# A change to a kernel

A Trainium2 kernel in raw Bass. Each change is traced through the code before it is run; then its result is given, and at the end why.

## The inputs

The reference program's inputs, by name, type and shape:

~~~text
x: float32 [512, 512]
src: int32 [16384]
dst: int32 [16384]
edge_type_4: int32 [16384]
edge_weight: float32 [16384]
L0_gnn_W: float32 [512, 512]
L0_gnn_b: float32 [512]
L0_gnn_diffusion_weights: float32 [4]
L1_gnn_W_self: float32 [512, 512]
L1_gnn_b_self: float32 [512]
L1_gnn_W_rel: float32 [4, 512, 512]
L1_gnn_b_rel: float32 [4, 512]
L1_gnn_ln1_g: float32 [512]
L1_gnn_ln1_b: float32 [512]
L1_gnn_ln2_g: float32 [512]
L1_gnn_ln2_b: float32 [512]
L1_gnn_W_ffn1: float32 [512, 1024]
L1_gnn_b_ffn1: float32 [1024]
L1_gnn_W_ffn2: float32 [1024, 512]
L1_gnn_b_ffn2: float32 [512]
L2_gnn_weight: float32 [512, 512]
L2_gnn_bias: float32 [512]
L3_gnn_Wl1: float32 [512, 512]
L3_gnn_bl1: float32 [512]
L3_gnn_Wr1: float32 [512, 512]
L3_gnn_Wl2: float32 [512, 512]
L3_gnn_bl2: float32 [512]
L3_gnn_Wr2: float32 [512, 512]
~~~

## The kernel

This version passes the check below. Parts that the changes do not touch are left out, as marked.

~~~python
from contextlib import ExitStack
import concourse.bass as bass
from concourse import mybir
F32 = mybir.dt.float32
F32R = mybir.dt.float32r
BF16 = mybir.dt.bfloat16
F16 = mybir.dt.float16
I32 = mybir.dt.int32
ALU = mybir.AluOpType
ACT = mybir.ActivationFunctionType
AX = mybir.AxisListType
PE, DVE = mybir.EngineType.PE, mybir.EngineType.DVE
P = 128
N = 512
D = 512
E = 16384
R = 4
NT = N // P
KT = D // P
CH = E // P
V = 3
WD = P // (V * R + 1)
NW = -(-N // WD)
WC = 4
WK = R * WD
WM = V * WK + WD
OUT_R = R + 1
GROUP = 4
UNROLL = 2 * GROUP
RING = UNROLL
LAST = NW - 1
LEAD = CH // 8
PACE = (CH - LEAD) // LAST
F1 = 2 * D
GT = F1 // P
EPS = 1e-5
HOPS = 3
assert N == D and WM <= P and LAST % UNROLL == 0 and LEAD + PACE * LAST == CH and E % P == 0
def gnn_program(nc, x_in, src_in, dst_in, typ_in, wgt_in, w0_in, b0_in, dw_in, wself_in, bself_in, wrel_in, brel_in,
                g1_in, be1_in, g2_in, be2_in, wf1_in, bf1_in, wf2_in, bf2_in, w2_in, b2_in,
                wl1_in, bl1_in, wr1_in, wl2_in, bl2_in, wr2_in, out):
    with ExitStack() as keep:
        def sem(name):
            return keep.enter_context(nc.semaphore(name))
        def sb(name, shape, dt):
            return keep.enter_context(nc.sbuf_tensor(name, shape, dt))
        wall = sb("wall", [P, OUT_R, NT, N], F32)
        x = sb("x", [P, NT, D], F32)
        ident = sb("ident", [P, P], F32)
        ones = sb("ones", [P, P], F32)
        psum = [keep.enter_context(nc.psum_tensor(f"bank{i}", [P, 512], F32)) for i in range(8)]
        eye = sb("eye", [P, 2 * N - P], F32)
        eps = sb("eps", [P, 1], F32)
        slow_flag = sb("slow_flag", [P, 1], I32)
        def load_flag(engine, kind):
            return engine.to_reg(nc.values_load_multi_w_load_instructions(
                slow_flag[0:1, 0:1], [kind], min_val=0, max_val=1,
                skip_runtime_bounds_check_because="the chip writes 0 or 1")[1][0])
# ... lines 59 to 63 left out
def build_matrices(nc, sem, wall, x, ident, ones, eye, eps, slow_flag, load_flag, psum, x_in, src_in, dst_in, typ_in,
                   wgt_in, w0_in, b0_in):
    with ExitStack() as ctx:
        def sb(name, shape, dt):
            return ctx.enter_context(nc.sbuf_tensor(name, shape, dt))
        src_hot = sb("src_hot", [P, CH, N], BF16)
        win = sb("win", [P, RING, WC, WM], BF16)
        key_hot = sb("key_hot", [P, RING, WC, WK], BF16)
        z_sb = sb("z_sb", [P, GROUP, N], F32)
        key_iota = sb("key_iota", [P, R, N], F16)
        key_t = sb("key_t", [P, CH], F32)
        src_t = sb("src_t", [P, CH], F32)
        dst_t = sb("dst_t", [P, CH], F32)
        parts = sb("parts", [P, CH, V], F32)
        win_lo = sb("win_lo", [P, NW], F32)
        next_dst_i = sb("next_dst_i", [P, 1], I32)
        next_dst = sb("next_dst", [P, 1], F32)
        viol = sb("viol", [P, 4], F32)
        first_chunk = sb("first_chunk", [P, NW], I32)
        b0 = sb("b0", [P, D], F32)
        whole = wall[:].rearrange("p r t n -> p (r t n)")
        room = [whole[:, i * OUT_R * N:(i + 1) * OUT_R * N] for i in range(NT)]
        key_iota_i = room[0][:, 0:R * N].bitcast(I32)
        h_t = z_sb
        w0 = room[2][:, 0:KT * D].rearrange("p (k n) -> p k n", k=KT)
        h = room[3][:, 0:NT * D].rearrange("p (t n) -> p t n", t=NT)
        taken = [0]
        def small(*shape):
            size = 1
            for n in shape:
                size *= n
            ap = room[1][:, taken[0]:taken[0] + size]
            taken[0] += size
            return ap.rearrange("p (a b) -> p a b", a=shape[0]) if len(shape) == 2 else ap
        e_int = small(3, P).bitcast(I32)
        e_wgt = small(P)
        e_f32 = small(3, P)
        wgt_t = small(CH)
        rest = small(2, CH)
        part_b = small(V, CH // 2).bitcast(BF16)
        chunk_cmp = small(2, NW)
        disorder = small(P)
        span = small(3, NW)
        stats = small(NT, 6)
        mean_var = small(NT, 2)
        std, rstd, shift = small(NT), small(NT), small(NT)
        slow_src, slow_key, zeros = src_hot[:, 0, :], src_hot[:, 1:2 + V, :], src_hot[:, 2 + V, :]
        dst_loaded, src_loaded, typ_loaded, wgt_loaded = (sem(f"{n}_loaded") for n in ("dst", "src", "typ", "wgt"))
        x_loaded = [sem(f"x{t}_loaded") for t in range(NT)]
        w0_loaded, b0_loaded = sem("w0_loaded"), sem("b0_loaded")
        next_set, next_loaded = sem("next_set"), sem("next_loaded")
        const_set, const_ready = sem("const_set"), sem("const_ready")
        iota_ready, eye_set = sem("iota_ready"), sem("eye_set")
        edges_ready, edges_t_ready = sem("edges_ready"), sem("edges_t_ready")
        cmp_ready, cmp_sum_ready, plan_ready = sem("cmp_ready"), sem("cmp_sum_ready"), sem("plan_ready")
        chain_sem = sem("build_chain")
        var_ready, std_ready, shift_ready, h_ready = sem("var0_ready"), sem("std0_ready"), sem("shift0_ready"), sem("h0_ready")
        t_ready, t_out, proj_ready, proj_out = sem("h0_t_ready"), sem("h0_t_out"), sem("proj_ready"), sem("proj_out")
        proj_biased, counts_t_ready = sem("proj_biased"), sem("counts_t_ready")
        hot_ready, key_hot_ready, dst_hot_ready, win_ready = (
            sem("hot_ready"), sem("key_hot_ready"), sem("dst_hot_ready"), sem("win_ready"))
        z_ready, z_copied, z_t_ready, summed, counted = (
            sem("z_ready"), sem("z_copied"), sem("z_t_ready"), sem("summed"), sem("counted"))
        slow_free, slow_ready, slow_sum, slow_out = sem("slow_free"), sem("slow_ready"), sem("slow_sum"), sem("slow_out")
        slow_cnt, slow_cnt_out, slow_zero = sem("slow_cnt"), sem("slow_cnt_out"), sem("slow_zero")
        z_bank = proj_bank = psum[0:4]
        z_t_bank = psum[4:8]
        t_bank, edge_bank, cmp_bank = psum[4:6], psum[6], psum[7]
        chunked = "(c e) -> c e"
        def load_starts(kind, w, n):
            return nc.values_load_multi_w_load_instructions(
                first_chunk[0:1, bass.ds(w, n)], [kind], min_val=0, max_val=CH - WC,
                skip_runtime_bounds_check_because="clamped to that on the chip")[1]
        def columns(w):
            return slice(N - WD, N) if w is LAST else bass.ds(w * WD, WD)
        block = ctx.enter_context(nc.Block())
        @block.sync
        def _(sp):
            sp.dma_start(e_int[:, 0, :], dst_in.rearrange(chunked, e=P)).then_inc(dst_loaded, 16)
            for t in range(NT):
                sp.dma_start(x[:, t, :], x_in[t * P:(t + 1) * P, :]).then_inc(x_loaded[t], 16)
            sp.dma_start(w0, w0_in.rearrange("(k p) n -> p k n", p=P)).then_inc(w0_loaded, 16)
        @block.gpsimd
        def _(pool):
            pool.memset(next_dst_i[:], N).then_inc(next_set, 1)
            pool.memset(ident[:], 0.0).then_inc(const_set, 1)
            pool.memset(ones[:], 1.0).then_inc(const_ready, 1)
            pool.memset(eps[:], EPS).then_inc(const_ready, 1)
            pool.iota(win_lo[:], pattern=[[WD, NW]], base=0, channel_multiplier=0,
                      allow_small_or_imprecise_dtypes=True).then_inc(const_set, 1)
            pool.wait_ge(const_set, 2)
            pool.memset(win_lo[:, LAST:NW], float(N - WD)).then_inc(const_ready, 1)
            pool.affine_select(out=ident[:], in_=ident[:], compare_op=ALU.not_equal, fill=1.0, base=0,
                               pattern=[[-1, P]], channel_multiplier=1).then_inc(const_ready, 1)
            pool.iota(key_iota_i, pattern=[[1, R * N]], base=0, channel_multiplier=0).then_inc(iota_ready, 1)
            pool.wait_ge(iota_ready, 1)
            pool.tensor_copy(key_iota[:].rearrange("p r n -> p (r n)"), key_iota_i).then_inc(iota_ready, 1)
            pool.dma_start(b0[:], b0_in.partition_broadcast(P)).then_inc(b0_loaded, 16)
            pool.memset(eye[:], 0.0).then_inc(eye_set, 1)
            pool.wait_ge(eye_set, 1)
            pool.affine_select(out=eye[:], in_=eye[:], compare_op=ALU.not_equal, fill=1.0, base=N - P,
                               pattern=[[-1, 2 * N - P]], channel_multiplier=1).then_inc(eye_set, 1)
            pool.wait_ge(plan_ready, 2)
            slow = load_flag(pool, mybir.EngineType.Pool)
            def weigh(w, n):
                starts = load_starts(mybir.EngineType.Pool, w, n)
                for j in range(n):
                    pool.wait_ge(key_hot_ready, w + j + 1)
                    pool.wait_ge(dst_hot_ready, w + j + 1)
                    hot = key_hot[:, j, :, :].unsqueeze(2).broadcast_to([P, WC, V, WK])
                    wgt = parts[:, bass.ds(starts[j], WC), :].unsqueeze(3).broadcast_to([P, WC, V, WK])
                    pool.tensor_tensor(win[:, j, :, 0:V * WK].rearrange("p c (v k) -> p c v k", v=V), hot, wgt, ALU.mult)\
                        .then_inc(win_ready, 1)
            with pool.If_eq(slow, 0):
                weigh(0, UNROLL)
                with pool.Fori(1, LAST // UNROLL) as i:
                    weigh(i * UNROLL, UNROLL)
                weigh(LAST, 1)
            pool.wait_ge(b0_loaded, 16)
            for m in range(NT):
                pool.wait_ge(proj_out, m + 1)
                pool.tensor_tensor(x[:, m, :], x[:, m, :], b0[:], ALU.add).then_inc(proj_biased, 1)
        @block.scalar
        def _(act):
            act.dma_start(e_int[:, 1, :], src_in.rearrange(chunked, e=P)).then_inc(src_loaded, 16)
            act.dma_start(e_int[:, 2, :], typ_in.rearrange(chunked, e=P)).then_inc(typ_loaded, 16)
            act.wait_ge(next_set, 1)
            act.dma_start(next_dst_i[0:CH - 1, :], dst_in.rearrange(chunked, e=P)[1:CH, 0:1],
                          allow_slow_non_contiguous=True).then_inc(next_loaded, 16)
            act.dma_start(e_wgt, wgt_in.rearrange(chunked, e=P)).then_inc(wgt_loaded, 16)
            act.wait_ge(const_ready, 4)
            def empty(t):
                act.wait_ge(t_ready, t + 1)
                act.activation(h_t[:, :, t * P:(t + 1) * P], t_bank[t % 2][:].rearrange("p (k n) -> p k n", k=KT),
                               ACT.Copy).then_inc(t_out, 1)
            for t in range(NT):
                act.wait_ge(var_ready, t + 1)
                act.activation(std[:, t:t + 1], mean_var[:, t, 1:2], ACT.Sqrt, bias=eps[:]).then_inc(std_ready, 1)
                act.wait_ge(shift_ready, t + 1)
                act.activation(h[:, t, :], x[:, t, :], ACT.Relu, bias=shift[:, t:t + 1], scale=rstd[:, t:t + 1])\
                    .then_inc(h_ready, 1)
                if t > 0:
                    empty(t - 1)
            empty(NT - 1)
            for m in range(NT):
                act.wait_ge(proj_ready, m + 1)
                act.activation(x[:, m, :], proj_bank[m][:], ACT.Copy).then_inc(proj_out, 1)
            act.wait_ge(plan_ready, 2)
            slow = load_flag(act, mybir.EngineType.Activation)
            def copy_sums(first, w, k):
                act.wait_ge(z_ready, w + 1)
                if not first:
                    act.wait_ge(z_t_ready, w - GROUP + 1)
                act.activation(z_sb[0:WM, k, :], z_bank[k][0:WM, :], ACT.Copy).then_inc(z_copied, 1)
            def copy_counts(w, k):
                act.wait_ge(summed, w + 1)
                got = z_t_bank[k][:, NT * V * WK:NT * WM].rearrange("p (t d) -> p t d", t=NT)
                act.activation(wall[:, R, :, columns(w)], got, ACT.Copy).then_inc(counted, 1)
            def pass_of_windows(first, i):
                for side in range(2):
                    w0 = i * UNROLL + side * GROUP
                    if not first:
                        for k in range(GROUP):
                            copy_counts(w0 - 2 * GROUP + k, k)
                    for k in range(GROUP):
                        copy_sums(first and side == 0, w0 + k, k)
            with act.If_eq(slow, 0):
                pass_of_windows(True, 0)
                with act.Fori(1, LAST // UNROLL) as i:
                    pass_of_windows(False, i)
                for k in range(GROUP):
                    copy_counts(LAST - 2 * GROUP + k, k)
                copy_sums(False, LAST, 0)
                for k in range(GROUP):
                    copy_counts(LAST - GROUP + k, k)
                act.wait_ge(counted, LAST)
                copy_counts(LAST, 0)
        @block.vector
        def _(dve):
            links = [0]
            def link(ins):
                links[0] += 1
                ins.then_inc(chain_sem, 1)
                dve.wait_ge(chain_sem, links[0])
            dve.wait_ge(dst_loaded, 16)
            dve.tensor_copy(e_f32[:, 0, :], e_int[:, 0, :]).then_inc(edges_ready, 1)
            dve.wait_ge(src_loaded, 16)
            dve.tensor_copy(e_f32[:, 1, :], e_int[:, 1, :]).then_inc(edges_ready, 1)
            dve.wait_ge(typ_loaded, 16)
            dve.scalar_tensor_tensor(e_f32[:, 2, :], e_int[:, 2, :], float(N), e_int[:, 0, :], ALU.mult, ALU.add)\
                .then_inc(edges_ready, 1)
            dve.wait_ge(edges_ready, 1)
            dve.wait_ge(const_ready, 3)
            dve.tensor_scalar(chunk_cmp[:, 0, :], win_lo[:], e_f32[:, 0, P - 1:P], None, ALU.is_gt).then_inc(cmp_ready, 1)
            link(dve.tensor_scalar(span[:, 0, :], win_lo[:], float(WD), None, ALU.add))
            dve.tensor_scalar(chunk_cmp[:, 1, :], span[:, 0, :], e_f32[:, 0, 0:1], None, ALU.is_gt).then_inc(cmp_ready, 1)
            dve.wait_ge(next_loaded, 16)
            link(dve.tensor_copy(next_dst[:], next_dst_i[:]))
            dve.tensor_tensor(viol[:, 1:2], e_f32[:, 0, P - 1:P], next_dst[:], ALU.is_gt).then_inc(cmp_ready, 1)
            link(dve.tensor_tensor(disorder[:, 0:P - 1], e_f32[:, 0, 0:P - 1], e_f32[:, 0, 1:P], ALU.is_gt))
            dve.tensor_reduce(viol[:, 0:1], disorder[:, 0:P - 1], AX.X, ALU.add).then_inc(cmp_ready, 1)
            def scale_and_shift(t):
                dve.wait_ge(std_ready, t + 1)
                link(dve.reciprocal(rstd[:, t:t + 1], std[:, t:t + 1]))
                dve.tensor_scalar(shift[:, t:t + 1], mean_var[:, t, 0:1], rstd[:, t:t + 1], -1.0, ALU.mult, ALU.mult)\
                    .then_inc(shift_ready, 1)
            for t in range(NT):
                dve.wait_ge(x_loaded[t], 16)
                link(dve.bn_stats(stats[:, t, :], x[:, t, :]))
                dve.bn_aggr(mean_var[:, t, :], stats[:, t, :]).then_inc(var_ready, 1)
                if t > 0:
                    scale_and_shift(t - 1)
            scale_and_shift(NT - 1)
            dve.wait_ge(edges_t_ready, 4)
            dve.tensor_copy(src_t[:], edge_bank[:, 0:P]).then_inc(edges_ready, 1)
            dve.tensor_copy(key_t[:], edge_bank[:, P:2 * P]).then_inc(edges_ready, 1)
            dve.tensor_copy(dst_t[:], edge_bank[:, 3 * P:4 * P]).then_inc(edges_ready, 1)
            link(dve.tensor_copy(wgt_t, edge_bank[:, 2 * P:3 * P]))
            link(dve.tensor_copy(part_b[:, 0, :], wgt_t))
            link(dve.tensor_tensor(rest[:, 0, :], wgt_t, part_b[:, 0, :], ALU.subtract))
            link(dve.tensor_copy(part_b[:, 1, :], rest[:, 0, :]))
            link(dve.tensor_tensor(rest[:, 1, :], rest[:, 0, :], part_b[:, 1, :], ALU.subtract))
            link(dve.tensor_copy(part_b[:, 2, :], rest[:, 1, :]))
            link(dve.tensor_copy(parts[:].rearrange("p c v -> p v c"), part_b))
            dve.wait_ge(cmp_sum_ready, 1)
            link(dve.tensor_scalar(span[:, 0, :], cmp_bank[:, 0:NW], float(CH - WC), None, ALU.min))
            dve.tensor_copy(first_chunk[:], span[:, 0, :]).then_inc(plan_ready, 1)
            link(dve.scalar_tensor_tensor(span[:, 2, :], win_lo[:], -float(PACE) / WD, span[:, 0, :], ALU.mult, ALU.add))
            link(dve.tensor_tensor(span[:, 1, :], cmp_bank[:, NW:2 * NW], span[:, 0, :], ALU.subtract))
            link(dve.scalar_tensor_tensor(span[:, 2, :], span[:, 2, :], float(LEAD + PACE - 2 * WC), span[:, 1, :],
                                          ALU.subtract, ALU.max))
            link(dve.tensor_scalar(span[:, 2, :], span[:, 2, :], float(WC), None, ALU.is_gt))
            link(dve.tensor_reduce(viol[:, 2:3], span[:, 2, :], AX.X, ALU.add))
            link(dve.tensor_copy(viol[:, 3:4], cmp_bank[:, 2 * NW:2 * NW + 1]))
            link(dve.tensor_tensor(span[:, 1, 0:1], viol[:, 2:3], viol[:, 3:4], ALU.add))
            dve.tensor_scalar(slow_flag[:], span[:, 1, 0:1], 0.0, None, ALU.is_gt).then_inc(plan_ready, 1)
            dve.wait_ge(plan_ready, 2)
            slow = load_flag(dve, DVE)
            dve.wait_ge(iota_ready, 2)
            dve.wait_ge(edges_ready, 6)
            def source_hot(n):
                dve.tensor_scalar(src_hot[:, bass.ds(n, 1), :].squeeze(1), key_iota[:, 0, :], src_t[:, bass.ds(n, 1)], None,
                                  ALU.is_equal).then_inc(hot_ready, 1)
            def window(first, w, place, start):
                if w is not LAST:
                    for c in range(PACE):
                        source_hot(w * PACE + LEAD + c)
                if not first:
                    dve.wait_ge(z_ready, w - RING + 1)
                here = bass.ds(start, WC)
                key = key_t[:, here].unsqueeze(2).unsqueeze(3).broadcast_to([P, WC, R, WD])
                want = key_iota[:, :, columns(w)].unsqueeze(1).broadcast_to([P, WC, R, WD])
                dve.tensor_tensor(key_hot[:, place, :, :].rearrange("p c (r d) -> p c r d", r=R), key, want, ALU.is_equal)\
                    .then_inc(key_hot_ready, 1)
                dst = dst_t[:, here].unsqueeze(2).broadcast_to([P, WC, WD])
                want = key_iota[:, 0, columns(w)].unsqueeze(1).broadcast_to([P, WC, WD])
                dve.tensor_tensor(win[:, place, :, V * WK:WM], dst, want, ALU.is_equal).then_inc(dst_hot_ready, 1)
            def sum_parts(w, k):
                dve.wait_ge(z_t_ready, w + 1)
                got = z_t_bank[k][:, 0:NT * V * WK].rearrange("p (v r d) -> p r d v", v=V, d=WD)
                dve.tensor_reduce(wall[:, 0:R, :, columns(w)].rearrange("p r t d -> p (r t) d"),
                                  got, AX.X, ALU.add).then_inc(summed, 1)
            def pass_of_windows(first, sums, i):
                starts = load_starts(DVE, i * UNROLL, UNROLL)
                for side in range(2):
                    if side >= sums:
                        for k in range(GROUP):
                            sum_parts(i * UNROLL + (side - 3) * GROUP + k, k)
                    for j in range(side * GROUP, (side + 1) * GROUP):
                        window(first, i * UNROLL + j, j, starts[j])
            with dve.If_eq(slow, 0):
                for c in range(LEAD):
                    source_hot(c)
                pass_of_windows(True, 2, 0)
                pass_of_windows(False, 1, 1)
                with dve.Fori(2, LAST // UNROLL) as i:
                    pass_of_windows(False, 0, i)
                start, = load_starts(DVE, LAST, 1)
                for k in range(GROUP):
                    sum_parts(LAST - 3 * GROUP + k, k)
                window(False, LAST, 0, start)
# ... lines 345 to 348 left out
            with dve.If_ne(slow, 0):
                dve.memset(zeros, 0.0).then_inc(slow_zero, 1)
                dve.memset(slow_src, 0.0).then_inc(slow_free, 1)
                with dve.Fori(0, R) as r:
                    with dve.Fori(0, CH) as c:
# ... lines 354 to 356 left out
                        for v in range(V):
                            dve.tensor_scalar(slow_key[:, v, :], key_iota[:, bass.ds(r, 1), :].squeeze(1),
                                              key_t[:, bass.ds(c, 1)], parts[:, bass.ds(c, 1), v], ALU.is_equal, ALU.mult)\
                                .then_inc(slow_ready, 1)
                        dve.tensor_scalar(slow_key[:, V, :], key_iota[:, bass.ds(r, 1), :].squeeze(1),
                                          key_t[:, bass.ds(c, 1)], None, ALU.is_equal).then_inc(slow_ready, 1)
                    dve.wait_ge(slow_sum, r + 1)
                    for t in range(NT):
                        dve.tensor_copy(wall[:, bass.ds(r, 1), t, :].squeeze(1), psum[t][:]).then_inc(slow_out, 1)
                dve.wait_ge(slow_cnt, 1)
                for t in range(NT):
                    dve.tensor_copy(wall[:, R, t, :], psum[NT + t][:]).then_inc(slow_cnt_out, 1)
        @block.tensor
        def _(pe):
            pe.wait_ge(const_ready, 4)
            pe.wait_ge(edges_ready, 2)
            pe.transpose(edge_bank[:, 0:P], e_f32[:, 1, :], ident[:]).then_inc(edges_t_ready, 1)
            pe.wait_ge(edges_ready, 3)
            pe.transpose(edge_bank[:, P:2 * P], e_f32[:, 2, :], ident[:]).then_inc(edges_t_ready, 1)
            pe.wait_ge(wgt_loaded, 16)
            pe.transpose(edge_bank[:, 2 * P:3 * P], e_wgt, ident[:]).then_inc(edges_t_ready, 1)
            pe.wait_ge(cmp_ready, 4)
            pe.transpose(edge_bank[:, 3 * P:4 * P], e_f32[:, 0, :], ident[:]).then_inc(edges_t_ready, 1)
            pe.matmul(cmp_bank[:, 0:2 * NW], ones[:], chunk_cmp.rearrange("p a w -> p (a w)"), start=True, stop=True)
            pe.matmul(cmp_bank[:, 2 * NW:2 * NW + 1], ones[:], viol[:, 0:1], start=False, stop=False, skip_group_check=True)
            pe.matmul(cmp_bank[:, 2 * NW:2 * NW + 1], ones[:], viol[:, 1:2], start=False, stop=True, skip_group_check=True)\
                .then_inc(cmp_sum_ready, 1)
            def fill_h(t):
                pe.wait_ge(h_ready, t + 1)
                if t >= 2:
                    pe.wait_ge(t_out, t - 1)
                for k in range(KT):
                    ins = pe.transpose(t_bank[t % 2][:, k * P:(k + 1) * P], h[:, t, k * P:(k + 1) * P], ident[:])
                ins.then_inc(t_ready, 1)
            fill_h(0)
            fill_h(1)
            pe.wait_ge(w0_loaded, 16)
            for m in range(NT):
                pe.wait_ge(t_out, m + 1)
                for k in range(KT):
                    ins = pe.matmul(proj_bank[m][:], h_t[:, k, m * P:(m + 1) * P], w0[:, k, :],
                                    start=(k == 0), stop=(k == KT - 1))
                ins.then_inc(proj_ready, 1)
                if m + 2 < NT:
                    fill_h(m + 2)
            pe.wait_ge(plan_ready, 2)
            slow = load_flag(pe, PE)
            def sums(first, w, k, place, start):
                pe.wait_ge(win_ready, w + 1)
                pe.wait_ge(hot_ready, CH if w is LAST else w * PACE + LEAD + PACE)
                if first:
                    pe.wait_ge(proj_out, k + 1)
                else:
                    pe.wait_ge(z_copied, w - GROUP + 1)
                for c in range(WC):
                    ins = pe.matmul(z_bank[k][0:WM, :], win[:, place, c, :],
                                    src_hot[:, bass.ds(start + c, 1), :].squeeze(1), start=(c == 0), stop=(c == WC - 1))
                ins.then_inc(z_ready, 1)
            def turn(first, w, k):
                pe.wait_ge(z_copied, w + 1)
                if not first:
                    pe.wait_ge(counted, w - GROUP + 1)
                blocks = z_t_bank[k][:, 0:NT * WM].rearrange("p (b t d) -> p b t d", t=NT, d=WD)
                for t in range(NT):
                    ins = pe.transpose(blocks[:, :, t, :], z_sb[0:WM, k, t * P:(t + 1) * P], ident[0:WM, 0:WM])
                ins.then_inc(z_t_ready, 1)
            def pass_of_windows(first, i):
                starts = load_starts(PE, i * UNROLL, UNROLL)
                for side in range(2):
                    w0 = i * UNROLL + side * GROUP
                    for k in range(GROUP):
                        sums(first and side == 0, w0 + k, k, side * GROUP + k, starts[side * GROUP + k])
                    for k in range(GROUP):
                        if not (first and side == 0):
                            turn(first, w0 - GROUP + k, k)
            def transpose_counts():
                for t in range(NT):
                    for s in range(NT):
                        ins = pe.transpose(psum[t][:, s * P:(s + 1) * P], wall[:, R, s, t * P:(t + 1) * P], ident[:])
                ins.then_inc(counts_t_ready, 1)
# ... lines 437 to 473 left out
FILLS = ([(H_REL, t) for t in range(NT)] + [(H_FFN, t) for t in range(NT)] + [(WL1, t) for t in range(NT)]
         + [(WR1, t) for t in range(NT)] + [(WL2, 0)] + [(H_GCN, t) for t in range(NT)] + [(WL2, t) for t in range(1, NT)]
         + [(what, t) for what in (H_SAGE1, WR2, H_SAGE2) for t in range(NT)])
def use_of(what, t):
    return FILLS.index((what, t))
def run_blocks(nc, sem, wall, x, ident, ones, eye, eps, load_flag, psum, x_in, dw_in, wself_in, bself_in, wrel_in, brel_in,
               g1_in, be1_in, g2_in, be2_in, wf1_in, bf1_in, wf2_in, bf2_in, w2_in, b2_in,
               wl1_in, bl1_in, wr1_in, wl2_in, bl2_in, wr2_in, out):
    with ExitStack() as ctx:
        def sb(name, shape, dt):
            return ctx.enter_context(nc.sbuf_tensor(name, shape, dt))
        slots = sb("slots", [P, 8, KT * D], F32)
        def place(n, k=KT):
            return slots[:, n:n + k // KT, :].rearrange("p a (k n) -> p (a k) n", k=KT)
# ... lines 488 to 496 left out
        def sage(q, k):
            return wall[:, q, k, :]
# ... lines 499 to 513 left out
        stats = sb("stats", [P, NT, 6], F32)
        mean_var = sb("mean_var", [P, NT, 2], F32)
        std = sb("std", [P, NT], F32)
        rstd = sb("rstd", [P, NT], F32)
        shift = sb("shift", [P, NT], F32)
# ... lines 519 to 536 left out
        TO_REL, MID, OUT_FFN, TO_GCN, TO_SAGE = range(5)
        NORMS = 5
        var_ready = [sem(f"var_ready{n}") for n in range(NORMS)]
        std_ready = [sem(f"std_ready{n}") for n in range(NORMS)]
        shift_ready = [sem(f"shift_ready{n}") for n in range(NORMS)]
# ... lines 542 to 558 left out
        main, t_bank, cnt_bank, misc_bank = psum[0:4], psum[4:6], psum[6], psum[7]
# ... lines 560 to 562 left out
        def row(ap):
            return ap.partition_broadcast(P)
        def tiled(ap, p=P):
            return ap.rearrange("(k p) n -> p k n", p=p)
        block = ctx.enter_context(nc.Block())
        @block.sync
        def _(sp):
            sp.dma_start(dw[:], row(dw_in)).then_inc(dw_loaded, 16)
            sp.dma_start(wself, tiled(wself_in)).then_inc(wself_loaded, 16)
            for to, of in ((bself, bself_in), (g1, g1_in), (be1, be1_in), (g2, g2_in), (be2, be2_in), (bf2, bf2_in)):
                sp.dma_start(to, row(of)).then_inc(rows_loaded, 16)
            for r in range(R):
                sp.dma_start(brel[r], row(brel_in[r])).then_inc(rel_rows_loaded, 16)
            sp.dma_start(bf1[:], bf1_in.rearrange("(g p) -> p g", p=P), allow_slow_non_contiguous=True)\
                .then_inc(bf1_loaded, 16)
            sp.wait_ge(lo_ready, NT)
            sp.wait_ge(acc_ready, NT)
            sp.dma_start(x[:], tiled(x_in)).then_inc(x_again_loaded, 16)
            for r in range(R):
                sp.dma_start(wrel[r], tiled(wrel_in[r])).then_inc(wrel_loaded[r], 16)
            sp.wait_ge(msg_ready, R * NT)
            sp.dma_start(wf1, tiled(wf1_in)).then_inc(wf1_loaded, 16)
            sp.dma_start(wf2, tiled(wf2_in)).then_inc(wf2_loaded, 16)
            sp.wait_ge(agg_ready, NT)
            sp.dma_start(sage_raw[0], tiled(wl1_in)).then_inc(sage_loaded[0], 16)
            sp.dma_start(w2, tiled(w2_in)).then_inc(w2_loaded, 16)
            sp.wait_ge(up_ready, GT)
            sp.dma_start(sage_raw[1], tiled(wr1_in)).then_inc(sage_loaded[1], 16)
            sp.dma_start(sage_raw[2], tiled(wl2_in)).then_inc(sage_loaded[2], 16)
            sp.wait_ge(down_ready, NT)
            sp.dma_start(sage_raw[3], tiled(wr2_in)).then_inc(sage_loaded[3], 16)
            for m in range(NT):
                sp.wait_ge(sage_out[1], m + 1)
                sp.dma_start(out[m * P:(m + 1) * P, :], x[:, m, :]).then_inc(out_stored, 16)
            sp.wait_ge(out_stored, 16 * NT)
        @block.gpsimd
        def _(pool):
            for t in range(NT):
                pool.wait_ge(hi_ready, t + 1)
                pool.tensor_tensor(lo[0][:, t, :], x[:, t, :], hi[0][:, t, :].bitcast(F32), ALU.subtract)\
                    .then_inc(lo_ready, 1)
            pool.tensor_tensor(wgt_sum, wall[:, 0, :, :], wall[:, 1, :, :], ALU.add).then_inc(wgt_add, 1)
            for r in range(2, R):
                pool.wait_ge(wgt_add, r - 1)
                pool.tensor_tensor(wgt_sum, wgt_sum, wall[:, r, :, :], ALU.add).then_inc(wgt_add, 1)
            pool.wait_ge(wgt_add, R - 1)
            pool.tensor_tensor(wgt_sum[:, 0:2, :], wgt_sum[:, 0:2, :], wgt_sum[:, 2:4, :], ALU.add).then_inc(wgt_add, 1)
            pool.wait_ge(wgt_add, R)
            pool.tensor_tensor(wgt_sum[:, 0, :], wgt_sum[:, 0, :], wgt_sum[:, 1, :], ALU.add).then_inc(wgt_add, 1)
            pool.tensor_copy(cnt_r[:], wall[:, R, :, :]).then_inc(cnt_r_ready, 1)
            pool.wait_ge(rows_loaded, 16 * 6)
            for t in range(NT):
                pool.wait_ge(t_ready, use_of(H_REL, t) + 1)
                pool.tensor_tensor(h[:, t, :], h[:, t, :], bself, ALU.add).then_inc(self_biased, 1)
                pool.wait_ge(h_ready[TO_REL], t + 1)
                pool.tensor_tensor(x[:, t, :], x[:, t, :], be2, ALU.add).then_inc(ln2_biased, 1)
            pool.wait_ge(msg_out, R * NT)
            for to, of in ((b2, b2_in), (bl1, bl1_in), (bl2, bl2_in)):
                pool.dma_start(to, row(of)).then_inc(late_rows_loaded, 16)
            for t in range(NT):
                pool.wait_ge(t_ready, use_of(H_FFN, t) + 1)
                pool.tensor_tensor(h[:, t, :], h[:, t, :], bf2, ALU.add).then_inc(ffn_biased, 1)
            pool.wait_ge(late_rows_loaded, 16 * 3)
            for t in range(NT):
                pool.wait_ge(h_ready[TO_GCN], t + 1)
                pool.tensor_tensor(x[:, t, :], x[:, t, :], b2, ALU.add).then_inc(gcn_biased, 1)
            for t in range(NT):
                pool.wait_ge(h_ready[TO_SAGE], t + 1)
                pool.wait_ge(split_hi[0], t + 1)
                pool.tensor_tensor(lo[1][:, t, :], h[:, t, :], hi[1][:, t, :].bitcast(F32), ALU.subtract)\
                    .then_inc(split_ready[0], 1)
            for t in range(NT):
                pool.tensor_tensor(x[:, t, :], x[:, t, :], bl2, ALU.add).then_inc(sage_biased, 1)
        @block.scalar
        def _(act):
            def root(n, t):
                act.wait_ge(var_ready[n], t + 1)
                act.activation(std[:, t:t + 1], mean_var[:, t, 1:2], ACT.Sqrt, bias=eps[:]).then_inc(std_ready[n], 1)
            def norm_relu(n, t):
                act.wait_ge(shift_ready[n], t + 1)
                act.activation(h[:, t, :], x[:, t, :], ACT.Relu, bias=shift[:, t:t + 1], scale=rstd[:, t:t + 1])\
                    .then_inc(h_ready[n], 1)
            def empty(use, to):
                act.wait_ge(t_ready, use + 1)
                act.activation(to, t_bank[use % 2][:].rearrange("p (a n) -> p a n", n=to.shape[-1]) if len(to.shape) == 3
                               else t_bank[use % 2][:], ACT.Copy).then_inc(t_out, 1)
            def empty_h(what, t):
                empty(use_of(what, t), h_t[:, :, t * P:(t + 1) * P])
            def empty_sage(what, q, k):
                empty(use_of(what, k), sage(q, k))
# ... lines 653 to 664 left out
            act.wait_ge(deg_ready, 1)
            act.activation(deg_root[:], out_deg[:], ACT.Sqrt).then_inc(deg_root_ready, 1)
            root(MID, 0)
            root(MID, 1)
# ... lines 669 to 718 left out
        def _(dve):
            links = [0]
            def link(ins):
                links[0] += 1
                ins.then_inc(chain_sem, 1)
                dve.wait_ge(chain_sem, links[0])
            def moments(n, t, rows):
                link(dve.bn_stats(stats[:, t, :], rows))
                dve.bn_aggr(mean_var[:, t, :], stats[:, t, :]).then_inc(var_ready[n], 1)
            def inverse_std(n, t):
                dve.wait_ge(std_ready[n], t + 1)
                link(dve.reciprocal(rstd[:, t:t + 1], std[:, t:t + 1]))
            def scale_and_shift(n, t):
                inverse_std(n, t)
                dve.tensor_scalar(shift[:, t:t + 1], mean_var[:, t, 0:1], rstd[:, t:t + 1], -1.0, ALU.mult, ALU.mult)\
                    .then_inc(shift_ready[n], 1)
            def affine_norm(n, t, rows, gain, plus, to):
                inverse_std(n, t)
                link(dve.scalar_tensor_tensor(rows, rows, mean_var[:, t, 0:1], gain, ALU.subtract, ALU.mult))
                return dve.scalar_tensor_tensor(to, rows, rstd[:, t:t + 1], plus, ALU.mult, ALU.add)
            def eye_of(t):
                return eye[:, N - P - t * P:2 * N - P - t * P]
# ... lines 741 to 745 left out
            link(dve.tensor_scalar(inv_row[:], row_sum[:], 1.0, None, ALU.max))
            dve.reciprocal(inv_row[:], inv_row[:]).then_inc(inv_row_ready, 1)
            dve.wait_ge(cnt_ready, 1)
            dve.tensor_scalar(inv_cnt[:], in_bank[:], 1.0, None, ALU.max).then_inc(cnt_kept, 1)
            dve.wait_ge(dw_loaded, 16)
            dve.wait_ge(inv_row_ready, 1)
            for i in range(HOPS):
                link(dve.tensor_scalar(dw_inv[:, i, :], inv_row[:], dw[:, i + 1:i + 2], None, ALU.mult))
            for m in range(NT):
                dve.tensor_scalar(h[:, m, :], x[:, m, :], dw[:, 0:1], None, ALU.mult).then_inc(acc_ready, 1)
            for i in range(1, HOPS + 1):
                for m in range(NT):
                    rows = hop_bank[i][m]
                    if i < HOPS:
                        dve.wait_ge(hi_ready, i * NT + m + 1)
                        dve.scalar_tensor_tensor(lo[i % 2][:, m, :], rows[:], inv_row[:, m:m + 1],
                                                 hi[i % 2][:, m, :].bitcast(F32), ALU.mult, ALU.subtract).then_inc(lo_ready, 1)
                    else:
                        dve.wait_ge(hop_ready, (i - 1) * NT + m + 1)
# ... lines 765 to 774 left out
            link(dve.tensor_scalar(wgt_deg[:], deg_bank[:, 0:NT], 1.0, None, ALU.max))
            dve.reciprocal(inv_wgt[:], wgt_deg[:]).then_inc(wgt_deg_out, 1)
            for m in range(NT):
                dve.wait_ge(self_ready, m + 1)
                dve.wait_ge(self_biased, m + 1)
                dve.tensor_tensor(h[:, m, :], main[m][:], h[:, m, :], ALU.add).then_inc(self_out, 1)
            for t in range(NT):
                link(dve.tensor_scalar(both_ways[:, t % 2, :], count[t], 0.0, None, ALU.is_gt))
                link(dve.tensor_reduce(out_deg[:, t:t + 1], both_ways[:, t % 2, :], AX.X, ALU.add))
            dve.tensor_scalar(out_deg[:], out_deg[:], 1.0, None, ALU.add).then_inc(deg_ready, 1)
            dve.wait_ge(rel_rows_loaded, 16 * R)
            for r in range(R):
# ... lines 787 to 789 left out
            dve.wait_ge(cnt_kept, 1)
            dve.reciprocal(inv_cnt[:], inv_cnt[:]).then_inc(inv_cnt_ready, 1)
            dve.wait_ge(deg_root_ready, 1)
            dve.reciprocal(inv_root[:], deg_root[:]).then_inc(inv_root_ready, 1)
            dve.wait_ge(wgt_deg_out, 1)
            for m in range(NT):
# ... lines 796 to 812 left out
            def gcn_adjacency(t):
                dve.wait_ge(cnt_t_ready, t + 1)
                half = misc_bank if t % 2 else cnt_bank
                dve.scalar_tensor_tensor(adj[:, t, :], half[:], 0.0, eye_of(t), ALU.is_gt, ALU.add).then_inc(adj_ready, 1)
            dve.wait_ge(inv_root_ready, 1)
            for half in range(2):
# ... lines 819 to 821 left out
                for m in pair:
                    dve.wait_ge(sup_hi, m + 1)
                    dve.scalar_tensor_tensor(lo[0][:, m, :], main[m][:], inv_root[:, m:m + 1], hi[0][:, m, :].bitcast(F32),
                                             ALU.mult, ALU.subtract).then_inc(sup_out, 1)
            def split_rows(t):
                dve.wait_ge(relu_ready, t + 1)
                dve.wait_ge(split_hi[1], t + 1)
                dve.tensor_tensor(lo[0][:, t, :], h[:, t, :], hi[0][:, t, :].bitcast(F32), ALU.subtract)\
                    .then_inc(split_ready[1], 1)
# ... lines 831 to 839 left out
            for layer in range(2):
                for k in range(KT):
                    dve.wait_ge(mean_ready[layer], k + 1)
                    dve.tensor_tensor(agg_t[layer][:, k, :], main[k][:], inv_cnt[:], ALU.mult).then_inc(mean_out[layer], 1)
                for m in range(NT):
                    dve.wait_ge(sage_ready[layer], m + 1)
# ... lines 846 to 858 left out
            def fill(use, blocks):
                if use >= 2:
                    pe.wait_ge(t_out, use - 1)
                for i, b in enumerate(blocks):
                    ins = pe.transpose(t_bank[use % 2][:, i * P:(i + 1) * P], b, ident[:])
                ins.then_inc(t_ready, 1)
            def fill_h(what, t, ready):
                pe.wait_ge(ready, t + 1)
                fill(use_of(what, t), [h[:, t, k * P:(k + 1) * P] for k in range(KT)])
            def fill_sage(what, q, k):
                pe.wait_ge(sage_loaded[q], 16)
                fill(use_of(what, k), [sage_raw[q][:, o, k * P:(k + 1) * P] for o in range(KT)])
            def transposed(what, t):
                pe.wait_ge(t_out, use_of(what, t) + 1)
            def product(bank, pairs, start=True, stop=True):
                for i, (left, right) in enumerate(pairs):
                    ins = pe.matmul(bank, left, right, start=start and i == 0, stop=stop and i == len(pairs) - 1)
                return ins
            def tile(t):
                return slice(t * P, (t + 1) * P)
            def rows_by(weight, m):
                return [(h_t[:, k, tile(m)], weight[:, k, :]) for k in range(KT)]
            def transpose_counts(tiles):
                for t in tiles:
                    if t >= 2:
                        pe.wait_ge(adj_ready, NT + t - 1)
                    bank = misc_bank if t % 2 else cnt_bank
                    for s in range(NT):
                        ins = pe.transpose(bank[:, tile(s)], count[s][:, tile(t)], ident[:])
                    ins.then_inc(cnt_t_ready, 1)
# ... lines 889 to 891 left out
                def hop(m, s):
                    ins = product(hop_bank[i][m][:], [(adj[:, s, tile(m)], part[src][:, s, :]) for part in (hi, lo)],
                                  start=(s == 0), stop=(s == NT - 1))
                    if s == NT - 1:
                        ins.then_inc(hop_ready, 1)
# ... lines 897 to 944 left out
            def up(g, nodes):
                return product(main[g % 4][:, nodes], [(wf1[:, k, tile(g)], h_t[:, k, nodes]) for k in range(KT)])
# ... lines 947 to 987 left out
            def gcn(m, s):
                ins = product(main[m][:], [(adj[:, s, tile(m)], part[0][:, s, :]) for part in (hi, lo)],
                              start=(s == 0), stop=(s == NT - 1))
                if s == NT - 1:
                    ins.then_inc(gcn_ready, 1)
# ... lines 993 to 1003 left out
            def means(layer, exact):
                for k in range(KT):
                    if exact:
                        pairs = [(part[1 - layer][:, s, tile(k)], cnt_r[:, s, :]) for s in range(NT) for part in (hi, lo)]
                    else:
                        pairs = [(h[:, s, tile(k)], count[s]) for s in range(NT)]
                    product(main[k][:], pairs).then_inc(mean_ready[layer], 1)
                    if layer == 0:
                        fill_sage(WR2, 3, k)
# ... lines 1013 to 1015 left out
                def own(m):
                    transposed(what, m)
                    product(sage_bank[m][:], [(h_t[:, k, tile(m)], sage(wr, k)) for k in range(KT)], stop=False)
# ... lines 1019 to 1049 left out
_INS = ['x', 'src', 'dst', 'edge_type_4', 'edge_weight', 'L0_gnn_W', 'L0_gnn_b', 'L0_gnn_diffusion_weights',
# ... lines 1051 to 1053 left out
def kernel(**inputs):
# ... lines 1055 to 1060 left out
    for name in _INS:
        a = _np.ascontiguousarray(inputs[name])
        arrays[f"in_{name}"] = a
        args.append(nc.dram_tensor(f"in_{name}", a.shape, _mybir.dt.from_np(a.dtype), kind="ExternalInput").ap())
    args.append(nc.dram_tensor("out", (N, D), F32, kind="ExternalOutput").ap())
# ... lines 1066 to 1069 left out
~~~

## The check

Each version is built for the chip and then run in the instruction-level simulator with its race detector on. The run must end, and the outputs must be finite and agree with the reference within bounds. A version can fail by a data race, a semaphore race, a deadlock, NaN or inf, wrong values, a read of memory that it has not written, or a refusal by the build. The simulator fills memory that was never written with NaN and refuses most reads of bytes that still belong to an earlier tile.

## Change 1, to the kernel above

~~~diff
--- before.py
+++ after.py
@@ -83,7 +83,7 @@
         b0 = sb("b0", [P, D], F32)
         whole = wall[:].rearrange("p r t n -> p (r t n)")
         room = [whole[:, i * OUT_R * N:(i + 1) * OUT_R * N] for i in range(NT)]
-        key_iota_i = room[0][:, 0:R * N].bitcast(I32)
+        iota_i = room[0][:, 0:N].bitcast(I32)
         h_t = z_sb
         w0 = room[2][:, 0:KT * D].rearrange("p (k n) -> p k n", k=KT)
         h = room[3][:, 0:NT * D].rearrange("p (t n) -> p t n", t=NT)
@@ -107,6 +107,7 @@
         stats = small(NT, 6)
         mean_var = small(NT, 2)
         std, rstd, shift = small(NT), small(NT), small(NT)
+        eps_root = small(1)
         slow_src, slow_key, zeros = src_hot[:, 0, :], src_hot[:, 1:2 + V, :], src_hot[:, 2 + V, :]
         dst_loaded, src_loaded, typ_loaded, wgt_loaded = (sem(f"{n}_loaded") for n in ("dst", "src", "typ", "wgt"))
         x_loaded = [sem(f"x{t}_loaded") for t in range(NT)]
@@ -128,7 +129,7 @@
         slow_cnt, slow_cnt_out, slow_zero = sem("slow_cnt"), sem("slow_cnt_out"), sem("slow_zero")
         z_bank = proj_bank = psum[0:4]
         z_t_bank = psum[4:8]
-        t_bank, edge_bank, cmp_bank = psum[4:6], psum[6], psum[7]
+        t_bank, src_bank, edge_bank, cmp_bank = psum[4:6], psum[3], psum[6], psum[7]
         chunked = "(c e) -> c e"
         def load_starts(kind, w, n):
             return nc.values_load_multi_w_load_instructions(
@@ -155,9 +156,7 @@
             pool.memset(win_lo[:, LAST:NW], float(N - WD)).then_inc(const_ready, 1)
             pool.affine_select(out=ident[:], in_=ident[:], compare_op=ALU.not_equal, fill=1.0, base=0,
                                pattern=[[-1, P]], channel_multiplier=1).then_inc(const_ready, 1)
-            pool.iota(key_iota_i, pattern=[[1, R * N]], base=0, channel_multiplier=0).then_inc(iota_ready, 1)
-            pool.wait_ge(iota_ready, 1)
-            pool.tensor_copy(key_iota[:].rearrange("p r n -> p (r n)"), key_iota_i).then_inc(iota_ready, 1)
+            pool.iota(iota_i, pattern=[[1, N]], base=0, channel_multiplier=0).then_inc(iota_ready, 1)
             pool.dma_start(b0[:], b0_in.partition_broadcast(P)).then_inc(b0_loaded, 16)
             pool.memset(eye[:], 0.0).then_inc(eye_set, 1)
             pool.wait_ge(eye_set, 1)
@@ -192,6 +191,7 @@
                           allow_slow_non_contiguous=True).then_inc(next_loaded, 16)
             act.dma_start(e_wgt, wgt_in.rearrange(chunked, e=P)).then_inc(wgt_loaded, 16)
             act.wait_ge(const_ready, 4)
+            act.activation(eps_root, eps[:], ACT.Sqrt)
             def empty(t):
                 act.wait_ge(t_ready, t + 1)
                 act.activation(h_t[:, :, t * P:(t + 1) * P], t_bank[t % 2][:].rearrange("p (k n) -> p k n", k=KT),
@@ -247,11 +247,26 @@
                 dve.wait_ge(chain_sem, links[0])
             dve.wait_ge(dst_loaded, 16)
             dve.tensor_copy(e_f32[:, 0, :], e_int[:, 0, :]).then_inc(edges_ready, 1)
+            dve.wait_ge(iota_ready, 1)
+            dve.tensor_copy(key_iota[:, 0, :], iota_i).then_inc(iota_ready, 1)
             dve.wait_ge(src_loaded, 16)
             dve.tensor_copy(e_f32[:, 1, :], e_int[:, 1, :]).then_inc(edges_ready, 1)
+            dve.wait_ge(iota_ready, 2)
+            for r in range(1, R):
+                dve.tensor_scalar(key_iota[:, r, :], key_iota[:, 0, :], float(r * N), None, ALU.add).then_inc(iota_ready, 1)
             dve.wait_ge(typ_loaded, 16)
             dve.scalar_tensor_tensor(e_f32[:, 2, :], e_int[:, 2, :], float(N), e_int[:, 0, :], ALU.mult, ALU.add)\
                 .then_inc(edges_ready, 1)
+            def moments(t):
+                dve.wait_ge(x_loaded[t], 16)
+                link(dve.bn_stats(stats[:, t, :], x[:, t, :]))
+                dve.bn_aggr(mean_var[:, t, :], stats[:, t, :]).then_inc(var_ready, 1)
+            def scale_and_shift(t):
+                dve.wait_ge(std_ready, t + 1)
+                link(dve.reciprocal(rstd[:, t:t + 1], std[:, t:t + 1]))
+                dve.tensor_scalar(shift[:, t:t + 1], mean_var[:, t, 0:1], rstd[:, t:t + 1], -1.0, ALU.mult, ALU.mult)\
+                    .then_inc(shift_ready, 1)
+            moments(0)
             dve.wait_ge(edges_ready, 1)
             dve.wait_ge(const_ready, 3)
             dve.tensor_scalar(chunk_cmp[:, 0, :], win_lo[:], e_f32[:, 0, P - 1:P], None, ALU.is_gt).then_inc(cmp_ready, 1)
@@ -262,20 +277,19 @@
             dve.tensor_tensor(viol[:, 1:2], e_f32[:, 0, P - 1:P], next_dst[:], ALU.is_gt).then_inc(cmp_ready, 1)
             link(dve.tensor_tensor(disorder[:, 0:P - 1], e_f32[:, 0, 0:P - 1], e_f32[:, 0, 1:P], ALU.is_gt))
             dve.tensor_reduce(viol[:, 0:1], disorder[:, 0:P - 1], AX.X, ALU.add).then_inc(cmp_ready, 1)
-            def scale_and_shift(t):
-                dve.wait_ge(std_ready, t + 1)
-                link(dve.reciprocal(rstd[:, t:t + 1], std[:, t:t + 1]))
-                dve.tensor_scalar(shift[:, t:t + 1], mean_var[:, t, 0:1], rstd[:, t:t + 1], -1.0, ALU.mult, ALU.mult)\
-                    .then_inc(shift_ready, 1)
-            for t in range(NT):
-                dve.wait_ge(x_loaded[t], 16)
-                link(dve.bn_stats(stats[:, t, :], x[:, t, :]))
-                dve.bn_aggr(mean_var[:, t, :], stats[:, t, :]).then_inc(var_ready, 1)
-                if t > 0:
-                    scale_and_shift(t - 1)
-            scale_and_shift(NT - 1)
+            scale_and_shift(0)
+            def source_hot(n):
+                dve.tensor_scalar(src_hot[:, bass.ds(n, 1), :].squeeze(1), key_iota[:, 0, :], src_t[:, bass.ds(n, 1)], None,
+                                  ALU.is_equal).then_inc(hot_ready, 1)
+            dve.wait_ge(edges_t_ready, 1)
+            dve.tensor_copy(src_t[:], src_bank[:, 0:P]).then_inc(edges_ready, 1)
+            dve.wait_ge(edges_ready, 4)
+            for t in range(1, NT):
+                moments(t)
+                for c in range((t - 1) * LEAD // NT, t * LEAD // NT):
+                    source_hot(c)
+                scale_and_shift(t)
             dve.wait_ge(edges_t_ready, 4)
-            dve.tensor_copy(src_t[:], edge_bank[:, 0:P]).then_inc(edges_ready, 1)
             dve.tensor_copy(key_t[:], edge_bank[:, P:2 * P]).then_inc(edges_ready, 1)
             dve.tensor_copy(dst_t[:], edge_bank[:, 3 * P:4 * P]).then_inc(edges_ready, 1)
             link(dve.tensor_copy(wgt_t, edge_bank[:, 2 * P:3 * P]))
@@ -299,11 +313,8 @@
             dve.tensor_scalar(slow_flag[:], span[:, 1, 0:1], 0.0, None, ALU.is_gt).then_inc(plan_ready, 1)
             dve.wait_ge(plan_ready, 2)
             slow = load_flag(dve, DVE)
-            dve.wait_ge(iota_ready, 2)
+            dve.wait_ge(iota_ready, R + 1)
             dve.wait_ge(edges_ready, 6)
-            def source_hot(n):
-                dve.tensor_scalar(src_hot[:, bass.ds(n, 1), :].squeeze(1), key_iota[:, 0, :], src_t[:, bass.ds(n, 1)], None,
-                                  ALU.is_equal).then_inc(hot_ready, 1)
             def window(first, w, place, start):
                 if w is not LAST:
                     for c in range(PACE):
@@ -332,7 +343,7 @@
                     for j in range(side * GROUP, (side + 1) * GROUP):
                         window(first, i * UNROLL + j, j, starts[j])
             with dve.If_eq(slow, 0):
-                for c in range(LEAD):
+                for c in range((NT - 1) * LEAD // NT, LEAD):
                     source_hot(c)
                 pass_of_windows(True, 2, 0)
                 pass_of_windows(False, 1, 1)
@@ -370,7 +381,7 @@
         def _(pe):
             pe.wait_ge(const_ready, 4)
             pe.wait_ge(edges_ready, 2)
-            pe.transpose(edge_bank[:, 0:P], e_f32[:, 1, :], ident[:]).then_inc(edges_t_ready, 1)
+            pe.transpose(src_bank[:, 0:P], e_f32[:, 1, :], ident[:]).then_inc(edges_t_ready, 1)
             pe.wait_ge(edges_ready, 3)
             pe.transpose(edge_bank[:, P:2 * P], e_f32[:, 2, :], ident[:]).then_inc(edges_t_ready, 1)
             pe.wait_ge(wgt_loaded, 16)
@@ -393,6 +404,8 @@
             pe.wait_ge(w0_loaded, 16)
             for m in range(NT):
                 pe.wait_ge(t_out, m + 1)
+                if m == NT - 1:
+                    pe.wait_ge(edges_ready, 4)
                 for k in range(KT):
                     ins = pe.matmul(proj_bank[m][:], h_t[:, k, m * P:(m + 1) * P], w0[:, k, :],
                                     start=(k == 0), stop=(k == KT - 1))
~~~

### Trace

1. Hunks in order.
- `iota_i` replaces `key_iota_i`: `room[0][:, 0:512]` as I32.
- New `eps_root = small(1)` in `room[1]`.
- New `src_bank = psum[3]`, which is also `proj_bank[3]` and `z_bank[3]`.
- Pool: the iota shrinks to N; its `iota_ready` wait and the copy to `key_iota` are removed.
- ACT: new `activation(eps_root, eps[:], ACT.Sqrt)` with no increment.
- DVE: builds `key_iota` (row 0 by copy, rows 1..3 by add); `moments(0)` moves early.
- DVE: `src_t` is copied from `src_bank`; `source_hot` 0..11 move ahead of the `slow` branch.
- DVE: `iota_ready` wait 2 becomes R+1 = 5; the fast branch does `source_hot` 12..15.
- PE: the src transpose goes to `src_bank`; projection m = 3 waits `edges_ready >= 4`.

2. Constants. WD = 128//13 = 9, NW = 57, LAST = 56, LEAD = 16, PACE = 2, CH = 128. `room[i]` holds 2560 floats. `room[1]` use: 384+128+384+128+256+192+114+128+171+24+8+12 = 1929, plus 1 = 1930, inside 2560.

3. `iota_ready`. Pool adds 1, the DVE copy makes 2, the three adds make 5. One producer follows the other through `dve.wait_ge(iota_ready, 1)`, so values are unambiguous. The adds read row 0 after `wait_ge(iota_ready, 2)`. The early `source_hot` calls read row 0 only, behind that same wait. `window` reads all rows after the wait for 5. Values: row r is r*512 + 0..511, at most 2047, exact in fp16. Operands: I32 to F16 copy and F16 add in SBUF on DVE, converted through fp32. The removed pool wait ordered only the removed copy.

4. Is `iota_i` overwritten early? It lies in `wall[:, 0, 0, :]`. Fast path: `sum_parts` on DVE writes it, long after the DVE read and the wait for 5. The slow path writes it on DVE as well. `copy_counts` writes `wall[:, R]`, offset 8192 up, in `room[3]`. The read is complete by `iota_ready >= 2`.

5. `edges_ready`. All increments are DVE's, in order: dst 1, src 2, key 3, `src_t` 4, `key_t` 5, `dst_t` 6. The sequence matches the former one. `dve.wait_ge(edges_ready, 4)` puts `src_t` ahead of `source_hot(0)`. PE's waits at 2 and 3 still mean src and key.

6. Bank 3. PE's first transpose writes `psum[3][:, 0:128]` and increments `edges_t_ready` to 1; DVE waits for 1 and reads. The transposes 2..4 go to bank 6, so no collision with that read; that is the reason for the separate bank. The next writer of bank 3 is projection m = 3, behind `pe.wait_ge(edges_ready, 4)`, with `start=(k == 0)` over the full bank. ACT reads it after `proj_ready >= 4`. Bank 6 is read by DVE only after `edges_t_ready >= 4`, columns 128..511, all written. Columns 0..127 of bank 6 now stay unwritten here; later `turn` writes `z_t_bank[2][:, 0:468]` before `sum_parts` and `copy_counts` read within 0..467.

7. Deadlock among the early waits? DVE order: `moments(0)` needs `x_loaded[0]` (SP, unconditional). The four `cmp_ready` increments need `const_ready >= 3` and `next_loaded`. `scale_and_shift(0)` needs `std_ready >= 1`: ACT waits `const_ready >= 4`, `var_ready >= 1`, both met. `edges_t_ready >= 1` needs `edges_ready >= 2`, met. Loop t = 1: `moments(1)`, hot 0..3, `scale_and_shift(1)` needs `std_ready >= 2`; ACT gets there after `shift_ready >= 1` and `var_ready >= 2`. t = 2: hot 4..7; `std_ready >= 3` needs ACT past `empty(0)`, so `t_ready >= 1`, so PE past `cmp_ready >= 4` (given before) and `h_ready >= 1`. t = 3: hot 8..11; `std_ready >= 4` needs `empty(1)`, `t_ready >= 2`, from `fill_h(1)` with `h_ready >= 2`. PE's wait at m = 3 for `edges_ready >= 4` is met before the loop. No cycle forms.

8. `hot_ready` count. Early: 12 increments for c = 0..11. Fast branch: `range(12, 16)` adds 4, total 16. Window w adds c = 2w+16, 2w+17; PE waits 2w+18; w = 55 ends at c = 127, count 128 = CH. Order of c is ascending as before, so the count n still means rows 0..n-1.

9. `eps_root`. Its input `eps` is ready by `const_ready >= 4`, all four increments. It has no reader and no increment. The question is whether a later write to those bytes is ordered after it. Offset in `whole`: 2560 + 1929 = 4489 = 2*2048 + 393, so `wall[:, 2, 0, 393]`. That element is written by DVE `sum_parts` of window 43 (columns 387..395), or by the slow-path copy at r = 2. The chain: ACT issues `eps_root`, then the Sqrt into `std[:, 0]` with `.then_inc(std_ready, 1)`; DVE waits `std_ready >= 1` long before `sum_parts`. The Trainium skill, "PSUM — Partial Sum Buffer", states that the ScalarE queue is strict FIFO and that an increment attached to an engine instruction fires on its completion. Many later ACT completions (`h_ready`, `z_copied`, via `z_t_ready`) also stand between. An earlier writer of that offset: none, since `taken` hands it out once and `room[0]` ends at 2560. The ACT neighbour `std[:, 0:1]` is at offset 1917 of `room[1]`, disjoint. The order rests on same-engine completion order, not on an increment of the instruction itself; this is the thinnest link.

10. Early `source_hot` against the slow path. Rows 0..11 of `src_hot` are now written on both paths. `slow_src` is row 0, `slow_key` rows 1..4, `zeros` row 5. The slow branch starts with DVE `memset(zeros)` and `memset(slow_src)`, a same-engine write after write. Between them lie `link` waits on later DVE instructions (`reciprocal` in `scale_and_shift(1)` and `(2)`, then the chain up to `plan_ready >= 2`). The memsets therefore follow the early rows and overwrite rows 0 and 5 of them. `hot_ready` stays at 12 there; the printed slow lines do not use it. Lines 354 to 356 and 437 to 473 are left out.

11. `moments(0)` writes `stats[:, 0]` and `mean_var[:, 0]`; `link` orders `bn_aggr`. `scale_and_shift(t)` reads `mean_var[:, t, 0:1]` after `std_ready >= t+1`, which follows `var_ready >= t+1`. `chain_sem` counts stay sequential, as `links` is counted at trace time and all of these links sit outside branches. `x[:, m]` is overwritten by ACT after `proj_ready`, downstream of `h_ready >= m+1` and so of `moments(m)`.

12. Weighing. Counts on `iota_ready`, `edges_ready` and `hot_ready` agree with their waits, and no wait cycle appears. The riskiest new access is the reuse of bank 3 by projection m = 3, closed by `pe.wait_ge(edges_ready, 4)`. The residual risk is the `eps_root` write without an increment, ordered against `sum_parts` only through the increments of ACT's later instructions; a race report there is possible but unlikely. The forecast is a pass.

Verdict before the run: it passes the check (chance of passing: 82 in 100).

### Result

The version passed the check.

## Why change 1 passed

A near version failed with a data race:

~~~text
PsumBankConflict: PSUM bank conflict (core 0): DVE READ(bank6) and the earlier PE WRITE(bank6) both use PSUM bank 6, partitions 0-31, and nothing orders them: the earlier instruction is PE instruction #4 and engine DVE is only synchronized with PE instructions through #1.
Prior Instruction I-1504 :  PE Matmult wait:S[cmp_ready]>=4 out=[dt.float32@bank6_set+384:[[512, 128], [1, 128]]] in=[dt.float32@ident_set:[[128, 128], [1, 128]], dt.float32@wall_set+3072:[[10240, 128], [1, 128]]] start_tensor_calc=True stop_tensor_calc=True is_transpose=True tile_size=(128, 128) tile_position=(0, 0)  update:S[edges_t_ready]++1
[cut]
~~~

From that version to this one:

~~~diff
--- before.py
+++ after.py
@@ -130,5 +130,5 @@
         z_bank = proj_bank = psum[0:4]
         z_t_bank = psum[4:8]
-        t_bank, edge_bank, cmp_bank = psum[4:6], psum[6], psum[7]
+        t_bank, src_bank, edge_bank, cmp_bank = psum[4:6], psum[3], psum[6], psum[7]
         chunked = "(c e) -> c e"
         def load_starts(kind, w, n):
@@ -283,5 +283,5 @@
                                   ALU.is_equal).then_inc(hot_ready, 1)
             dve.wait_ge(edges_t_ready, 1)
-            dve.tensor_copy(src_t[:], edge_bank[:, 0:P]).then_inc(edges_ready, 1)
+            dve.tensor_copy(src_t[:], src_bank[:, 0:P]).then_inc(edges_ready, 1)
             dve.wait_ge(edges_ready, 4)
             for t in range(1, NT):
@@ -382,5 +382,5 @@
             pe.wait_ge(const_ready, 4)
             pe.wait_ge(edges_ready, 2)
-            pe.transpose(edge_bank[:, 0:P], e_f32[:, 1, :], ident[:]).then_inc(edges_t_ready, 1)
+            pe.transpose(src_bank[:, 0:P], e_f32[:, 1, :], ident[:]).then_inc(edges_t_ready, 1)
             pe.wait_ge(edges_ready, 3)
             pe.transpose(edge_bank[:, P:2 * P], e_f32[:, 2, :], ident[:]).then_inc(edges_t_ready, 1)
@@ -405,4 +405,6 @@
             for m in range(NT):
                 pe.wait_ge(t_out, m + 1)
+                if m == NT - 1:
+                    pe.wait_ge(edges_ready, 4)
                 for k in range(KT):
                     ins = pe.matmul(proj_bank[m][:], h_t[:, k, m * P:(m + 1) * P], w0[:, k, :],
~~~

The tightest place is the early copy into `src_t`, which now runs after `dve.wait_ge(edges_t_ready, 1)` instead of the wait for 4. At count 1 only the first transpose is known to be complete. The other three write `edge_bank`, which is `psum[6]`, and that count does not order them.

The near version read `edge_bank[:, 0:P]` there. Its message names a DVE read of bank 6 against PE instruction #4, the transpose behind `cmp_ready >= 4` at `bank6_set+384`, that is `edge_bank[:, 3 * P:4 * P]`, with DVE synchronized only through #1. The read is cut from the message; the `src_t` copy is the only printed DVE read of bank 6 that stands ahead of `dve.wait_ge(edges_t_ready, 4)`. Columns 0..127 and 384..511 are disjoint, but the deciding rule ignores columns. The Trainium skill, "PSUM — Partial Sum Buffer", states that two engines on one bank and quadrant at once collide even on disjoint columns, with an error status and wrong reads. The message applies the same rule.

This version sends the transpose to `src_bank[:, 0:P]`, `psum[3]`, which nothing else touches until `proj_bank[3]` is written. That write stands behind `pe.wait_ge(edges_ready, 4)`, and 4 is the increment of the `src_t` copy. A version with `src_bank` but without that wait is not shown. In the original kernel the copy was protected by `dve.wait_ge(edges_t_ready, 4)`.

On a chip. No chip run of this version is shown, and a pass in the simulator leaves that open.

The trace in hindsight. Step 6 decided it: it gave the separate bank as the guard against transposes 2..4 and closed the reuse of bank 3. The sum of step 2 (1929, then 1930) and the offsets of step 9 (4489, `wall[:, 2, 0, 393]`, window 43, `std` at 1917) hold on a recount. The pass settles the `eps_root` doubt for the simulator only. Step 10 rests partly on left-out lines, among them PE's slow path.

To carry over. When a PSUM read moves up to a smaller semaphore count, list every later access by another engine, read or write, to the same bank and quadrant, whatever its columns. If the data moves to another bank, check that the next writer of that bank is ordered after the read, as here by a wait for the read's own increment.
